# A change to a kernel

A Trainium2 kernel in raw Bass. Each change is traced through the code before it is run; then its result is given, and at the end why.

## The inputs

The reference program's inputs, by name, type and shape:

~~~text
x: float32 [16, 128, 256]
ctx_2048: float32 [16, 128, 256]
L0_attn_Wq: float32 [256, 256]
L0_attn_bq: float32 [256]
L0_attn_Wk: float32 [64, 256]
L0_attn_bk: float32 [64]
L0_attn_Wv: float32 [64, 256]
L0_attn_bv: float32 [64]
L0_attn_Wo: float32 [256, 256]
L0_attn_bo: float32 [256]
L0_attn_q_gain: float32 [16]
L0_xattn_time_decay: float32 [256]
L0_xattn_time_first: float32 [256]
L0_ffn_up_weight: float32 [1024, 256]
L0_ffn_down_weight: float32 [256, 1024]
L0_ffn_up_scale: float32 [1024]
L0_ffn_down_scale: float32 [256]
L0_ffn_output_scale: float32 [1]
~~~

## The kernel

This version passes the check below. Parts that the changes do not touch are left out, as marked.

~~~python
from contextlib import ExitStack
import numpy as np
import concourse.bass as bass
from concourse import mybir
ALU = mybir.AluOpType
ACT = mybir.ActivationFunctionType
F32 = mybir.dt.float32
F16 = mybir.dt.float16
BF16 = mybir.dt.bfloat16
I32 = mybir.dt.int32
AX_X = mybir.AxisListType.X
B, S, D = 16, 128, 256
H, KVH = 16, 4
HD = D // H
KVD = KVH * HD
NQK = H + KVH
DFF = 1024
T = 2
PAIRS = B // T
NC = D // 128
NJ = DFF // 128
E = D + 2 * KVD
REP = H // KVH
VW = 32
MASKED = -1e30
BLOCKS = NQK // 2
QBLOCKS = H // 2
RMS_EPS = 1.1920929e-07
LN_EPS = 1e-5
LN_MAX = float(D) ** 0.5
# ... lines 31 to 34 left out
def active(p):
    return not isinstance(p, int) or 0 <= p < PAIRS
def build(nc, x, xT, ctxT, wqkv, bqkv, gains, wo, bo, decay_in, first_in, up, down, up_s, down_s, out_s,
          rope_cos, rope_sin, ident_in, out):
    with ExitStack() as ctx:
        def sb(name, shape, dt=F32):
            return ctx.enter_context(nc.sbuf_tensor(name, shape, dt))
        def sem(name):
            return ctx.enter_context(nc.semaphore(name))
        bank = [ctx.enter_context(nc.psum_tensor(f"bank{n}", [128, 512], F32)) for n in range(8)]
        ring = [bank[6], bank[7]]
        wqkv_sb = sb("wqkv_sb", [128, NC, E])
        wo_sb = sb("wo_sb", [128, NC, D])
# ... lines 48 to 50 left out
        bo_b = sb("bo_b", [128, D])
        dsc_b = sb("dsc_b", [128, D])
# ... lines 53 to 55 left out
        id_f = sb("id_f", [128, 128])
        id_h = sb("id_h", [128, 128], F16)
        id_b = sb("id_b", [128, 128], BF16)
        mask_f = sb("mask_f", [128, REP, S])
        mask_sb = sb("mask_sb", [128, REP, S], BF16)
        up_f = sb("up_f", [128, NC, DFF])
        up_sb = sb("up_sb", [128, NC, DFF], F16)
        dn_f = sb("dn_f", [128, NJ, D])
        dn_sb = sb("dn_sb", [128, NJ, D], BF16)
# ... lines 65 to 74 left out
        dec_sb = sb("dec_sb", [128, 2, NC, T, S])
        half_neg = sb("half_neg", [128, T * NQK])
        ln_max = sb("ln_max", [128, 1])
        xT_sb = sb("xT_sb", [128, NC, T, S])
        x_sb = sb("x_sb", [128, T, D])
        ctxT_sb = sb("ctxT_sb", [128, NC, T, S])
        xb_sb = sb("xb_sb", [128, T, D])
        qk = sb("qk", [128, T * NQK, HD])
        v_new = sb("v_new", [128, T, KVH, HD])
        v_sb = sb("v_sb", [128, T, KVH, VW])
# ... lines 85 to 92 left out
        rscale = sb("rscale", [128, T * NQK])
        rope_a = sb("rope_a", [128, T * NQK, HD])
        rope_b = sb("rope_b", [128, T * NQK, HD])
        rot = sb("rot", [128, T * NQK, HD])
        qn = sb("qn", [128, T * NQK, HD])
        stack = sb("stack", [128, T, NQK, 4, HD], F16)
        qT_sb = sb("qT_sb", [128, T, QBLOCKS, 128], F16)
        kT_sb = sb("kT_sb", [128, T, 2, 128], F16)
        probs = sb("probs", [128, KVH, REP, 128])
        prec = sb("prec", [128, T, H])
        att_un = sb("att_un", [128, T, REP, S])
        att = sb("att", [128, T, H, HD])
        attT_sb = sb("attT_sb", [128, NC, T, 128])
        r1 = sb("r1", [128, T, D])
        x1 = sb("x1", [128, T, D])
        stats = [sb(f"stats{n}", [128, T, 6]) for n in range(3)]
        mv = [sb(f"mv{n}", [128, T, 2]) for n in range(3)]
        veps = [sb(f"veps{n}", [128, T]) for n in range(3)]
        rstd = [sb(f"rstd{n}", [128, T]) for n in range(3)]
        ke = sb("ke", [128, 2, NC, T, S])
# ... lines 113 to 122 stand in the diff
        x2_keep = sb("x2_keep", [128, T, D])
        x2hi = sb("x2hi", [128, NC, T, S], F16)
        x2lo = sb("x2lo", [128, NC, T, S], F16)
        hid = sb("hid", [128, NJ, T * S])
        hid_hi = sb("hid_hi", [128, NJ, T * S], F16)
        hid_lo = sb("hid_lo", [128, NJ, T * S], F16)
        o3 = sb("o3", [128, T, D])
        r3 = sb("r3", [128, T, D])
        outb = sb("outb", [128, T, D])
        names = dict(
# ... lines 133 to 143 stand in the diff
        project_in = sem("project_in")
        norm_in = sem("norm_in")
        params_in = sem("params_in")
        ffn_in = sem("ffn_in")
# ... lines 148 to 151 left out
        def done(eng, name, p, k=None):
            eng.wait_ge(sems[name], p * names[name] + (names[name] if k is None else k))
        def freed(eng, name, p, back=1, k=None):
            if not (isinstance(p, int) and p < back):
                done(eng, name, p - back, k)
# ... lines 157 to 162 left out
        consts = [(id_f[:], ident_in), (wo_sb[:], wo), (tdec[:], decay_in), (tfirst[:], first_in), (ups_sb[:], up_s),
# ... lines 164 to 178 left out
        def _(sp):
# ... lines 180 to 190 left out
            def step(i):
# ... lines 192 to 197 left out
                if active(i - 3):
                    done(sp, "x2_done", i - 3)
                    freed(sp, "r3_done", i - 3)
                    sp.dma_start(x2_keep[:], x2[:]).then_inc(sems["kept"], 16)
                if active(i - 4):
                    done(sp, "out_done", i - 4)
                    sp.dma_start(out[i - 4], outb[:]).then_inc(sems["stored"], 16)
# ... lines 205 to 213 left out
            sp.wait_ge(sems["stored"], 16 * PAIRS)
        @block.tensor
        def _(pe):
            pe.wait_ge(project_in, PROJECT_IN)
            def heads_to_rows(p):
                done(pe, "stack_done", p)
                freed(pe, "z_done", p, 2)
                for t in range(T):
                    for b in range(2):
                        mm = nc.tensor.transpose(bank[5].bitcast(F16)[:, (2 * t + b) * 128:(2 * t + b + 1) * 128],
                                                 stack[:, t, H + 2 * b:H + 2 * b + 2, :, :].rearrange("p h r d -> p (h r d)"),
# ... lines 225 to 271 stand in the diff
                    mm = nc.tensor.transpose(bank[4 - 2 * t][:, j * 128:(j + 1) * 128], att_un[:, t, j, :], id_f[:])
                mm.then_inc(sems["un_tr"], 1)
            def project(p):
                done(pe, "xT_in", p)
                for t in range(T):
                    if not first(p):
                        done(pe, f"q{t}_out", p - 1)
                    for c in range(NC):
                        mm = nc.tensor.matmul(bank[3 * t][:, 0:E], xT_sb[:, c, t, :], wqkv_sb[:, c, :],
                                              start=(c == 0), stop=(c == NC - 1))
                    mm.then_inc(sems["qkv_mm"], 1)
            def attention_to_channels(p):
                done(pe, "att_done", p)
                a = att[:].rearrange("p t h d -> p t (h d)")
                for c in range(NC):
                    for t in range(T):
                        mm = nc.tensor.transpose(bank[4][:, (2 * c + t) * 128:(2 * c + t + 1) * 128],
                                                 a[:, t, c * 128:(c + 1) * 128], id_f[:])
                mm.then_inc(sems["attT_tr"], 1)
            def project_out(p):
                done(pe, "attT_out", p)
                for t in range(T):
                    for c in range(NC):
# ... lines 295 to 318 stand in the diff
                    j = 2 * n + s
# ... lines 320 to 326 stand in the diff
                            m += 1
                mm.then_inc(sems["up_mm"], 1)
            def x1_to_channels(p, i):
                done(pe, "x1_done", p)
                if active(i - 1):
                    done(pe, "kT_out", i - 1)
                else:
                    freed(pe, "z_done", p)
                for c in range(NC):
                    for t in range(T):
                        mm = nc.tensor.transpose(bank[5][:, (2 * c + t) * 128:(2 * c + t + 1) * 128],
                                                 x1[:, t, c * 128:(c + 1) * 128], id_f[:])
                mm.then_inc(sems["x1T_tr"], 1)
            def x2_to_channels(p, i):
                done(pe, "x2_done", p)
                if active(i - 2):
                    done(pe, "attT_out", i - 2)
                else:
                    freed(pe, "x2lo_done", p)
                for c in range(NC):
                    for t in range(T):
                        mm = nc.tensor.transpose(bank[4][:, (2 * c + t) * 128:(2 * c + t + 1) * 128],
                                                 x2[:, t, c * 128:(c + 1) * 128], id_f[:])
# ... lines 350 to 356 stand in the diff
                        done(pe, "hidlo_done", p, j // 2 + 1)
                    for m, part in enumerate((hid_hi, hid_lo)):
                        mm = nc.tensor.matmul(bank[1][:, t * D:(t + 1) * D], part[:, j, t * S:(t + 1) * S],
                                              dn_sb[:, j, :], start=(j == 0 and m == 0),
                                              stop=(j == NJ - 1 and m == 1))
                mm.then_inc(sems["dn_mm"], 1)
            def step(i):
# ... lines 364 to 367 left out
                    pe.wait_ge(signs_done, 1 + NJ)
                if active(i - 1):
                    heads_to_rows(i - 1)
                if active(i - 3):
# ... lines 372 to 403 stand in the diff
        @block.scalar
        def _(act):
            nc.scalar.preload_act_table_set("natural_log_exp_and_others")
            def mixer_constants():
                act.wait_ge(params_in, PARAMS)
                nc.scalar.activation(tdec2[:], tdec[:], ACT.Exp).then_inc(setup_act, 1)
                act.wait_ge(setup_act, 1)
                nc.scalar.activation(tdec[:], tdec2[:], ACT.Exp, scale=-1.0).then_inc(setup_act, 1)
                act.wait_ge(setup_dve, MIXER_IN + 2)
                nc.scalar.activation(e_state[:], u_pos[:], ACT.Exp, scale=-1.0).then_inc(setup_act, 1)
                nc.scalar.activation(e_now[:], u_neg[:], ACT.Exp).then_inc(setup_act, 1)
# ... lines 415 to 418 left out
            def to_rows(p):
                done(act, "kT_tr", p)
                freed(act, "scores_mm", p)
                nc.scalar.activation(kT_sb[:], bank[5].bitcast(F16)[:, 0:512].rearrange("p (t b s) -> p t b s", t=T, b=2),
                                     ACT.Copy).then_inc(sems["kT_out"], 1)
# ... lines 424 to 457 stand in the diff
                nc.scalar.activation(hid_hi[:, 2 * n:2 * n + 2], hid[:, 2 * n:2 * n + 2], ACT.Copy)\
                    .then_inc(sems["hidhi_done"], 1)
            def step(i):
                if active(i - 1):
                    to_rows(i - 1)
                if active(i - 3):
                    done(act, "x2T_tr", i - 3)
                    freed(act, "up_mm", i - 3)
                    nc.scalar.activation(x2hi[:].rearrange("p c t s -> p (c t s)"), bank[4][:], ACT.Copy)\
                        .then_inc(sems["x2hi_done"], 1)
                if active(i - 2):
                    done(act, "x1T_tr", i - 2)
                    freed(act, "ratio_done", i - 2)
                    for c in range(NC):
                        nc.scalar.activation(ke[:, 1, c], bank[5][:, c * T * S:(c + 1) * T * S]
# ... lines 473 to 489 stand in the diff
                    done(act, "ln_rms", i)
# ... lines 491 to 514 stand in the diff
                    else:
                        act.wait_ge(consts_done, 8)
# ... lines 517 to 531 stand in the diff
                if isinstance(i, int) and i == 1:
                    signs()
            pipeline(act, step)
        @block.gpsimd
        def _(pool):
            nc.gpsimd.memset(half_neg[:], -0.5).then_inc(consts_done, 1)
            nc.gpsimd.memset(ln_max[:], -LN_MAX).then_inc(consts_done, 1)
            nc.gpsimd.memset(v_sb[:], 1.0).then_inc(consts_done, 1)
            pool.wait_ge(params_in, PARAMS)
            nc.gpsimd.tensor_copy(id_h[:], id_f[:]).then_inc(consts_done, 1)
            nc.gpsimd.tensor_copy(id_b[:], id_f[:]).then_inc(consts_done, 1)
            nc.gpsimd.memset(mask_f[:], 0.0).then_inc(consts_done, 1)
            pool.wait_ge(consts_done, 6)
            nc.gpsimd.affine_select(out=mask_f[:], in_=mask_f[:], compare_op=ALU.is_ge, fill=pool.to_reg(MASKED),
                                    base=0, pattern=[[0, REP], [1, S]], channel_multiplier=-1).then_inc(consts_done, 1)
            pool.wait_ge(consts_done, 7)
            nc.gpsimd.tensor_copy(mask_sb[:], mask_f[:]).then_inc(consts_done, 1)
            pool.wait_ge(consts_done, 8)
            def inverse_root(n, p):
                done(pool, f"ag{n + 1}", p)
                alone(pool)
                nc.gpsimd.tensor_scalar(veps[n][:], mv[n][:, :, 1], LN_EPS, 1.0, ALU.add, ALU.mult)\
                    .then_inc(sems[f"ve{n + 1}"], 1)
                done(pool, f"ve{n + 1}", p)
                nc.gpsimd.tensor_tensor(rstd[n][:], veps[n][:], half_neg[:, 0:T], ALU.pow)\
                    .then_inc(sems[f"rs{n + 1}"], 1)
            def rope_products(p):
# ... lines 559 to 565 stand in the diff
                for to, of in ((0, half), (half, 0)):
                    s = sin_sb[:, to:to + half].unsqueeze(1).to_broadcast([128, T * NQK, half])
                    nc.gpsimd.tensor_tensor(rope_b[:, :, to:to + half], qk[:, :, of:of + half], s, ALU.mult)\
                        .then_inc(sems["rope_done"], 1)
            def step(i):
                if active(i - 2):
                    inverse_root(0, i - 2)
# ... lines 573 to 577 left out
                    nc.gpsimd.tensor_tensor(ke[:, 0], ke[:, 1], ctxT_sb[:], ALU.mult).then_inc(sems["kv_done"], 1)
                    done(pool, "kv_done", p)
                    freed(pool, "ratio_done", p)
                    for c in range(NC):
                        alone(pool)
                        nc.gpsimd.tensor_scalar(now[:, :, c].rearrange("p a t s -> p a (t s)"),
# ... lines 584 to 607 stand in the diff
        def _(dve):
            dve.wait_ge(project_in, PROJECT_IN)
            def gains_constants():
                nc.vector.memset(gain_b[:], -0.5).then_inc(setup_dve, 1)
                dve.wait_ge(norm_in, NORM_IN)
                dve.wait_ge(setup_dve, 1)
                nc.vector.tensor_scalar(gain_b[:, :, 0:H], gain_in[:], -0.5 * HD ** -0.5, None, ALU.mult)\
                    .then_inc(setup_dve, 1)
                dve.wait_ge(setup_dve, 2)
            def mixer_constants():
# ... lines 618 to 626 left out
                nc.vector.tensor_scalar(dsc_b[:], dsc_b[:], osc_b[:, 0:1], None, ALU.mult).then_inc(setup_dve, 1)
                dve.wait_ge(setup_act, 2)
                dve.wait_ge(setup_dve, MIXER_IN + 7)
                for c in range(NC):
                    nc.vector.tensor_scalar(dec_sb[:, :, c].rearrange("p a t s -> p a (t s)"),
                                            dec_sb[:, :, c].rearrange("p a t s -> p a (t s)"),
                                            tdec[:, c:c + 1], None, ALU.mult).then_inc(setup_dve, 1)
# ... lines 634 to 636 left out
            def attend_norm(p, t):
                done(dve, "un_tr", p, t + 1)
                o = bank[4 - 2 * t][:].rearrange("p (j g d) -> p j g d", j=REP, g=KVH)
                nc.vector.reciprocal(prec[:, t].rearrange("p (j g) -> p j g", j=REP), o[:, :, :, HD])\
                    .then_inc(sems["prec_done"], 1)
                done(dve, "prec_done", p, t + 1)
                freed(dve, "attT_tr", p)
                nc.vector.tensor_tensor(att[:, t].rearrange("p (g j) d -> p j g d", g=KVH), o[:, :, :, 0:HD],
                                        prec[:, t].rearrange("p (j g) -> p j g", j=REP).unsqueeze(3)
                                        .to_broadcast([128, REP, KVH, HD]), ALU.mult).then_inc(sems["att_done"], 1)
            def moments(n, p, rows):
                for t in range(T):
                    nc.vector.bn_stats(stats[n][:, t], rows[:, t, :]).then_inc(sems[f"bn{n + 1}"], 1)
                for t in range(T):
                    done(dve, f"bn{n + 1}", p, t + 1)
                    alone(dve)
                    nc.vector.bn_aggr(mv[n][:, t], stats[n][:, t]).then_inc(sems[f"ag{n + 1}"], 1)
            def normed(n, p, rows, to, name):
                done(dve, f"rs{n + 1}", p)
                for t in range(T):
                    nc.vector.tensor_scalar(to[:, t], rows[:, t, :], mv[n][:, t, 0:1], rstd[n][:, t:t + 1],
                                            ALU.subtract, ALU.mult).then_inc(sems[name], 1)
            W = NC * T * S
            def scan(p):
                done(dve, "now_done", p)
                nc.vector.tensor_tensor_scan(state[:, 1:2 * W + 1], dec_sb[:].rearrange("p a c t s -> p (a c t s)"),
                                             ke[:].rearrange("p a c t s -> p (a c t s)"), 0.0, ALU.mult, ALU.add)\
                    .then_inc(sems["scan_done"], 1)
            def mix(p):
                done(dve, "scan_done", p)
                nc.vector.tensor_copy(state[:, 0:2 * W].rearrange("p (n s) -> p n s", s=S)[:, :, 0:1],
                                      ke[:].rearrange("p a c t s -> p (a c t) s")[:, :, 0:1]).then_inc(sems["fix_done"], 1)
                done(dve, "fix_done", p)
                for c in range(NC):
                    nc.vector.scalar_tensor_tensor(
                        ratio[:, :, c].rearrange("p a t s -> p a (t s)"),
                        state[:, 0:2 * W].rearrange("p (a c n) -> p a c n", a=2, c=NC)[:, :, c, :],
                        e_state[:, c:c + 1], now[:, :, c].rearrange("p a t s -> p a (t s)"),
                        ALU.mult, ALU.add).then_inc(sems["ratio_done"], 1)
            def down_weights():
                dve.wait_ge(setup_act, 5)
                for j in range(NJ):
                    nc.vector.tensor_scalar(dn_sb[:, j], dn_f[:, j], ups_pow[:, j:j + 1], None, ALU.mult)\
                        .then_inc(signs_done, 1)
            def newton_rms(p):
                done(dve, "y0_done", p)
                nc.vector.tensor_tensor(ysq[:], y0[:], y0[:], ALU.mult).then_inc(sems["ysq_done"], 1)
                done(dve, "ysq_done", p)
                nc.vector.tensor_tensor(vy[:], ysq[:], msq[:], ALU.mult).then_inc(sems["vy_done"], 1)
                done(dve, "vy_done", p)
                nc.vector.scalar_tensor_tensor(ny0[:], vy[:], 3.0, y0[:], ALU.subtract, ALU.mult)\
                    .then_inc(sems["ny0_done"], 1)
                done(dve, "ny0_done", p)
                nc.vector.tensor_tensor(rscale[:], ny0[:], gain_b[:].rearrange("p t h -> p (t h)"), ALU.mult)\
                    .then_inc(sems["rscale_done"], 1)
            def low_bits(p, ns):
                for n in ns:
                    done(dve, "hidhi_done", p, n + 1)
                    nc.vector.tensor_tensor(hid_lo[:, 2 * n:2 * n + 2], hid[:, 2 * n:2 * n + 2],
                                            hid_hi[:, 2 * n:2 * n + 2], ALU.subtract).then_inc(sems["hidlo_done"], 1)
            def fill_stack(p):
                done(dve, "hi_done", p)
                nc.vector.tensor_tensor(stack[:, :, :, 1, :].rearrange("p t h d -> p (t h) d"), qn[:],
                                        stack[:, :, :, 0, :].rearrange("p t h d -> p (t h) d"), ALU.subtract)\
                    .then_inc(sems["lo_done"], 1)
                done(dve, "lo_done", p)
                nc.vector.tensor_copy(stack[:, :, 0:H, 2:4, :].rearrange("p t h r d -> p t h (r d)"),
                                      stack[:, :, 0:H, 0:2, :].rearrange("p t h r d -> p t h (r d)"))\
                    .then_inc(sems["stack_done"], 1)
# ... lines 706 to 712 stand in the diff
                if active(i - 2):
                    p = i - 2
                    done(dve, "wo_mm", p)
                    done(dve, "xb_done", p)
                    nc.vector.tensor_tensor(r1[:].rearrange("p t d -> p (t d)"), bank[2][:],
                                            xb_sb[:].rearrange("p t d -> p (t d)"), ALU.add).then_inc(sems["r1_done"], 1)
                    done(dve, "r1_done", p)
                    moments(0, p, r1)
                if active(i - 1):
                    p = i - 1
                    done(dve, "qT_tr", p, 1)
                    freed(dve, "scores_mm", p)
                    nc.vector.tensor_copy(qT_sb[:, 1].rearrange("p b s -> p (b s)"), bank[3].bitcast(F16)[:])\
                        .then_inc(sems["q1_out"], 1)
                if active(i - 2):
                    freed(dve, "x1T_tr", i - 2)
                    normed(0, i - 2, r1, x1, "x1_done")
                if active(i - 3):
                    done(dve, "x2hi_done", i - 3)
                    nc.vector.tensor_tensor(x2lo[:].rearrange("p c t s -> p (c t s)"), bank[4][:],
                                            x2hi[:].rearrange("p c t s -> p (c t s)"), ALU.subtract)\
                        .then_inc(sems["x2lo_done"], 1)
                if active(i - 4):
                    p = i - 4
                    done(dve, "dn_mm", p)
                    freed(dve, "r3_done", p)
# ... lines 739 to 746 stand in the diff
                        ins = nc.vector.tensor_tensor(qk[:, t * NQK:(t + 1) * NQK, :].rearrange("p h d -> p (h d)"),
                                                      bank[3 * t][:, 0:NQK * HD], bqk_b[:, 0:NQK * HD], ALU.add)
                    ins.then_inc(sems["qk_out"], 1)
                    freed(dve, "v_ready", i)
                    for t in range(T):
                        ins = nc.vector.tensor_tensor(v_new[:, t],
                                                      bank[3 * t][:, NQK * HD:E].rearrange("p (g d) -> p g d", g=KVH),
# ... lines 754 to 811 stand in the diff
                    down_weights()
            pipeline(dve, step)
def kernel(x, ctx_2048, L0_attn_Wq, L0_attn_bq, L0_attn_Wk, L0_attn_bk, L0_attn_Wv, L0_attn_bv, L0_attn_Wo,
# ... lines 815 to 821 left out
    wq = a(L0_attn_Wq).reshape(H, HD, D)[order].reshape(D, D)
    bq = a(L0_attn_bq).reshape(H, HD)[order].reshape(D)
    def chunked(w):
        return np.ascontiguousarray(w.reshape(-1, 128, w.shape[1]).transpose(1, 0, 2))
    def to_channels(v):
        return np.ascontiguousarray(a(v).reshape(PAIRS, T, S, NC, 128).transpose(0, 4, 3, 1, 2))
    inv_freq = (np.float32(1.0) / np.float32(10000.0) ** (np.arange(0, HD, 2, dtype=np.float32) / np.float32(HD)))
    freqs = np.outer(np.arange(S, dtype=np.float32), inv_freq.astype(np.float32)).astype(np.float32)
    cos, sin = np.cos(freqs), np.sin(freqs)
    arrays = {
        "x": np.ascontiguousarray(a(x).reshape(PAIRS, T, S, D).transpose(0, 2, 1, 3)),
# ... lines 833 to 852 left out
    result = nc.dram_tensor("out_dram", (PAIRS, S, T, D), F32, kind="ExternalOutput").ap()
# ... lines 854 to 856 left out
    return np.ascontiguousarray(got.reshape(PAIRS, S, T, D).transpose(0, 2, 1, 3)).reshape(B, S, D)
~~~

## The check

Each version is built for the chip and then run in the instruction-level simulator with its race detector on. The run must end, and the outputs must be finite and agree with the reference within bounds. A version can fail by a data race, a semaphore race, a deadlock, NaN or inf, wrong values, a read of memory that it has not written, or a refusal by the build. The simulator fills memory that was never written with NaN and refuses most reads of bytes that still belong to an earlier tile.

## Change 1, to the kernel above

~~~diff
--- before.py
+++ after.py
@@ -113,10 +113,7 @@
         state = sb("state", [128, 2 * NC * T * S + 2])
         now = sb("now", [128, 2, NC, T, S])
         ratio = sb("ratio", [128, 2, NC, T, S])
-        lnden = sb("lnden", [128, NC, T, S])
-        rec0 = sb("rec0", [128, NC, T, S])
-        newt = sb("newt", [128, NC, T, S])
-        nrec = sb("nrec", [128, NC, T, S])
+        rec = sb("rec", [128, NC, T, S])
         ny = sb("ny", [128, NC, T, S])
         zT = sb("zT", [128, NC, T, S])
         x2 = sb("x2", [128, T, D])
@@ -133,11 +130,11 @@
             xT_in=16, x_in=16, ctx_in=16, stored=16,
             qkv_mm=2, kT_tr=1, qT_tr=2, scores_mm=8, pv_mm=8, attT_tr=1, wo_mm=1, x1T_tr=1, zT_tr=1,
             x2T_tr=1, un_out=2, un_tr=2, up_mm=4, dn_mm=2,
-            qk_out=1, v_out=1, sq_done=1, ssum_done=1, msq_done=1, rinv_done=1, rscale_done=1, rope_done=3, v_ready=1, ln_rms=1, y0_done=1, ysq_done=1, vy_done=1, ny0_done=1,
+            qk_out=1, v_out=1, sq_done=1, ssum_done=1, msq_done=1, rscale_done=1, rope_done=3, v_ready=1, ln_rms=1, y0_done=1, ysq_done=1, vy_done=1, ny0_done=1,
             rot_done=1, qn_done=1, hi_done=1, lo_done=1, stack_done=3, kT_out=1, q0_out=1, q1_out=1,
             probs_done=8, prec_done=2, att_done=2, attT_out=1, xb_done=1, r1_done=1, bn1=2, ag1=2, ve1=1,
             rs1=1, x1_done=2, ek_done=2, kv_done=1, now_done=2, scan_done=1, fix_done=1, ratio_done=2,
-            ln_done=1, rec0_done=1, newt_done=1, nrec_done=1, ny_done=1, z_done=1, bn2=2, ag2=2, ve2=1,
+            rec_done=1, ny_done=1, z_done=1, bn2=2, ag2=2, ve2=1,
             rs2=1, x2_done=2, kept=16, x2hi_done=1, x2lo_done=1, hid_done=8, hidhi_done=4, hidlo_done=4,
             o3_done=1, r3_done=1, bn3=2, ag3=2, ve3=1, rs3=1, out_done=2)
         sems = {n: sem(n) for n in names}
@@ -225,47 +222,40 @@
                                                  id_h[:])
                 mm.then_inc(sems["kT_tr"], 1)
                 for t in (1, 0):
-                    if t == 0:
-                        freed(pe, "x2_done", p, 2)
+                    freed(pe, "hid_done", p, 3, k=6 + 2 * t)
                     for b in range(QBLOCKS):
                         mm = nc.tensor.transpose(bank[3 * t].bitcast(F16)[:, b * 128:(b + 1) * 128],
                                                  stack[:, t, 2 * b:2 * b + 2, :, :].rearrange("p h r d -> p (h r d)"),
                                                  id_h[:])
                     mm.then_inc(sems["qT_tr"], 1)
-            def attend(p, t):
-                for g in range(KVH + 2):
-                    if g < KVH:
-                        n = t * KVH + g
-                        if n == 0:
-                            done(pe, "kT_out", p)
-                            done(pe, "v_ready", p)
-                        if g == 0:
-                            done(pe, f"q{t}_out", p)
-                        if g >= 2:
-                            done(pe, "probs_done", p, n - 1)
-                        elif t == 0:
-                            freed(pe, "hid_done", p, 3, k=6 + 2 * g)
-                        elif active(p - 2):
-                            done(pe, "hid_done", p - 2, 2 + 2 * g)
-                        else:
-                            done(pe, "probs_done", p, n - 1)
-                        r = 64 * (g % 2)
-                        nc.tensor.matmul(ring[n % 2][:], kT_sb[r:r + 64, t, g // 2, :],
-                                         qT_sb[r:r + 64, t, 4 * (g // 2):4 * (g // 2) + 4, :].rearrange("p a b -> p (a b)"),
-                                         start=True, stop=False)
-                        nc.tensor.matmul(ring[n % 2][:], id_b[:], mask_sb[:].rearrange("p j s -> p (j s)"),
-                                         start=False, stop=True).then_inc(sems["scores_mm"], 1)
-                    if g >= 2:
-                        n = t * KVH + g - 2
-                        if n == 0:
-                            freed(pe, "x2lo_done", p, 2)
-                        elif n == KVH:
-                            freed(pe, "r1_done", p)
-                        done(pe, "probs_done", p, n + 1)
-                        r = VW * (g - 2)
-                        nc.tensor.matmul(bank[4 - 2 * t][r:r + VW, :], v_sb[:, t, g - 2, :],
-                                         probs[:, g - 2].rearrange("p j s -> p (j s)"),
-                                         start=True, stop=True).then_inc(sems["pv_mm"], 1)
+            def scores(p, n):
+                t, g = n // KVH, n % KVH
+                if n == 0:
+                    done(pe, "kT_out", p)
+                if g == 0:
+                    done(pe, f"q{t}_out", p)
+                if n >= 2:
+                    done(pe, "probs_done", p, n - 1)
+                else:
+                    freed(pe, "probs_done", p, k=T * KVH - 1 + n)
+                r = 64 * (g % 2)
+                nc.tensor.matmul(ring[n % 2][:], kT_sb[r:r + 64, t, g // 2, :],
+                                 qT_sb[r:r + 64, t, 4 * (g // 2):4 * (g // 2) + 4, :].rearrange("p a b -> p (a b)"),
+                                 start=True, stop=False)
+                nc.tensor.matmul(ring[n % 2][:], id_b[:], mask_sb[:].rearrange("p j s -> p (j s)"),
+                                 start=False, stop=True).then_inc(sems["scores_mm"], 1)
+            def products(p, n):
+                t, g = n // KVH, n % KVH
+                if n == 0:
+                    done(pe, "v_ready", p)
+                    freed(pe, "x2lo_done", p, 2)
+                elif n == KVH:
+                    freed(pe, "r1_done", p)
+                done(pe, "probs_done", p, n + 1)
+                r = VW * g
+                nc.tensor.matmul(bank[4 - 2 * t][r:r + VW, :], v_sb[:, t, g, :],
+                                 probs[:, g].rearrange("p j s -> p (j s)"),
+                                 start=True, stop=True).then_inc(sems["pv_mm"], 1)
             def attention_to_tokens(p, t):
                 done(pe, "un_out", p, t + 1)
                 for j in range(REP):
@@ -295,24 +285,23 @@
                         mm = nc.tensor.matmul(bank[2][:, t * D:(t + 1) * D], attT_sb[:, c, t, :], wo_sb[:, c, :],
                                               start=(c == 0), stop=(c == NC - 1))
                 mm.then_inc(sems["wo_mm"], 1)
-            def mixed_to_tokens(p, i):
+            def mixed_to_tokens(p):
                 done(pe, "z_done", p)
-                if active(i):
-                    done(pe, "v_out", i)
-                elif active(i - 1):
-                    done(pe, "q0_out", i - 1)
+                freed(pe, "o3_done", p, 2)
                 for t in range(T):
                     for c in range(NC):
-                        mm = nc.tensor.transpose(bank[0][:, t * D + c * 128:t * D + (c + 1) * 128], zT[:, c, t, :], id_f[:])
+                        mm = nc.tensor.transpose(bank[1][:, t * D + c * 128:t * D + (c + 1) * 128], zT[:, c, t, :], id_f[:])
                 mm.then_inc(sems["zT_tr"], 1)
             def ffn_up(p, i, n):
                 if n == 0:
                     done(pe, "x2hi_done", p)
                     done(pe, "x2lo_done", p)
-                if active(i - 1):
-                    done(pe, "probs_done", i - 1, KVH * (n // 2) + 3 + n % 2)
-                elif n >= 2:
+                if n >= 2:
                     done(pe, "hid_done", p, 2 * (n - 1))
+                elif active(i):
+                    done(pe, "v_out", i)
+                elif active(i - 1):
+                    done(pe, f"q{n}_out", i - 1)
                 else:
                     freed(pe, "hid_done", p, k=2 * (n + 3))
                 for s in range(2):
@@ -320,7 +309,7 @@
                     m = 0
                     for c in range(NC):
                         for part in (x2hi, x2lo):
-                            mm = nc.tensor.matmul(ring[n % 2][:, s * T * S:(s + 1) * T * S],
+                            mm = nc.tensor.matmul(bank[3 * (n % 2)][:, s * T * S:(s + 1) * T * S],
                                                   up_sb[:, c, j * 128:(j + 1) * 128],
                                                   part[:, c, :, :].rearrange("p t s -> p (t s)"),
                                                   start=(m == 0), stop=(m == 2 * NC - 1))
@@ -350,7 +339,10 @@
                 mm.then_inc(sems["x2T_tr"], 1)
             def ffn_down(p, t):
                 if t == 0:
-                    freed(pe, "o3_done", p)
+                    if active(p + 1):
+                        done(pe, "x2_done", p + 1)
+                    else:
+                        freed(pe, "o3_done", p)
                 for j in range(NJ):
                     if t == 0 and j % 2 == 0:
                         done(pe, "hidhi_done", p, j // 2 + 1)
@@ -372,32 +364,41 @@
                     x2_to_channels(i - 3, i)
                 if active(i - 4):
                     ffn_down(i - 4, 0)
+                    ffn_down(i - 4, 1)
                 if active(i - 2):
                     x1_to_channels(i - 2, i)
-                if active(i - 4):
-                    ffn_down(i - 4, 1)
+                if active(i - 1):
+                    scores(i - 1, 0)
+                    scores(i - 1, 1)
                 if active(i):
                     project(i)
                 if active(i - 1):
-                    attend(i - 1, 0)
+                    for n in range(4):
+                        scores(i - 1, n + 2)
+                        products(i - 1, n)
                 if active(i - 3):
                     ffn_up(i - 3, i, 0)
+                if active(i - 1):
+                    scores(i - 1, 6)
+                    products(i - 1, 4)
+                    attention_to_tokens(i - 1, 0)
+                    scores(i - 1, 7)
+                    products(i - 1, 5)
+                if active(i - 3):
                     ffn_up(i - 3, i, 1)
                 if active(i - 1):
-                    attention_to_tokens(i - 1, 0)
-                    attend(i - 1, 1)
+                    products(i - 1, 6)
+                    products(i - 1, 7)
                 if active(i - 3):
                     ffn_up(i - 3, i, 2)
                 if active(i - 1):
                     attention_to_tokens(i - 1, 1)
                 if active(i - 3):
                     ffn_up(i - 3, i, 3)
-                if active(i - 2):
-                    if active(i - 1):
-                        attention_to_channels(i - 1)
-                    mixed_to_tokens(i - 2, i)
-                elif active(i - 1):
+                if active(i - 1):
                     attention_to_channels(i - 1)
+                if active(i - 2):
+                    mixed_to_tokens(i - 2)
                 if active(i - 1):
                     project_out(i - 1)
             pipeline(pe, step)
@@ -424,34 +425,27 @@
                 done(act, "qT_tr", p)
                 nc.scalar.activation(qT_sb[:, 0], bank[0].bitcast(F16)[:].rearrange("p (b s) -> p b s", b=QBLOCKS),
                                      ACT.Copy).then_inc(sems["q0_out"], 1)
-            def exps(p, t, gs):
-                for g in gs:
-                    n = t * KVH + g
+            def exps(p, *ns):
+                for n in ns:
                     done(act, "scores_mm", p, n + 1)
                     if n >= KVH:
                         done(act, "pv_mm", p, n - KVH + 1)
                     else:
                         freed(act, "pv_mm", p, k=n + KVH + 1)
-                    nc.scalar.activation(probs[:, g].rearrange("p a b -> p (a b)"), ring[n % 2][:], ACT.Exp)\
+                    nc.scalar.activation(probs[:, n % KVH].rearrange("p a b -> p (a b)"), ring[n % 2][:], ACT.Exp)\
                         .then_inc(sems["probs_done"], 1)
             def take_products(p, t):
                 done(act, "pv_mm", p, KVH * (t + 1))
                 freed(act, "un_tr", p, k=t + 1)
                 nc.scalar.activation(att_un[:, t].rearrange("p j s -> p (j s)"), bank[4 - 2 * t][:], ACT.Copy)\
                     .then_inc(sems["un_out"], 1)
-            def reciprocal_guess(p):
-                done(act, "ratio_done", p)
-                nc.scalar.activation(lnden[:], ratio[:, 1], ACT.Ln).then_inc(sems["ln_done"], 1)
-                done(act, "ln_done", p)
-                freed(act, "nrec_done", p)
-                nc.scalar.activation(rec0[:], lnden[:], ACT.Exp, scale=-1.0).then_inc(sems["rec0_done"], 1)
             def relu(p, n):
                 if n == 0:
                     freed(act, "hidlo_done", p)
                     freed(act, "dn_mm", p)
                 done(act, "up_mm", p, n + 1)
                 for j in (2 * n, 2 * n + 1):
-                    nc.scalar.activation(hid[:, j, :], ring[n % 2][:, (j % 2) * T * S:(j % 2 + 1) * T * S],
+                    nc.scalar.activation(hid[:, j, :], bank[3 * (n % 2)][:, (j % 2) * T * S:(j % 2 + 1) * T * S],
                                          ACT.Relu, scale=ups_man[:, j:j + 1]).then_inc(sems["hid_done"], 1)
             def high_bits(p, n):
                 done(act, "hid_done", p, 2 * n + 2)
@@ -473,17 +467,14 @@
                                              .rearrange("p (t s) -> p t s", t=T), ACT.Exp, bias=ln_max[:, 0:1])\
                             .then_inc(sems["ek_done"], 1)
                 if active(i - 1):
-                    exps(i - 1, 0, (0, 1))
+                    exps(i - 1, 0, 1, 2)
                 if active(i):
                     done(act, "qk_out", i)
                     freed(act, "ssum_done", i)
                     nc.scalar.activation(sq[:], qk[:], ACT.Square).then_inc(sems["sq_done"], 1)
                 if active(i - 1):
-                    exps(i - 1, 0, (2,))
-                if active(i - 1):
-                    exps(i - 1, 0, (3,))
-                if active(i - 2):
-                    reciprocal_guess(i - 2)
+                    exps(i - 1, 3, 4, 5)
+                    take_products(i - 1, 0)
                 if active(i):
                     done(act, "msq_done", i)
                     nc.scalar.activation(lnms[:], msq[:], ACT.Ln).then_inc(sems["ln_rms"], 1)
@@ -491,24 +482,30 @@
                     freed(act, "ny0_done", i)
                     nc.scalar.activation(y0[:], lnms[:], ACT.Exp, scale=-0.5).then_inc(sems["y0_done"], 1)
                 if active(i - 1):
-                    take_products(i - 1, 0)
+                    exps(i - 1, 6)
                 if active(i - 3):
                     relu(i - 3, 0)
+                if active(i - 1):
+                    exps(i - 1, 7)
+                if active(i - 3):
                     relu(i - 3, 1)
-                if active(i - 1):
-                    exps(i - 1, 1, (0, 1, 2))
-                if active(i - 3):
-                    high_bits(i - 3, 0)
-                if active(i - 1):
-                    exps(i - 1, 1, (3,))
-                if active(i - 3):
-                    high_bits(i - 3, 1)
                 if active(i):
                     done(act, "qn_done", i)
                     nc.scalar.activation(stack[:, :, :, 0, :].rearrange("p t h d -> p (t h) d"), qn[:], ACT.Copy)\
                         .then_inc(sems["hi_done"], 1)
                 if active(i - 1):
                     take_products(i - 1, 1)
+                if active(i - 3):
+                    high_bits(i - 3, 0)
+                    relu(i - 3, 2)
+                    high_bits(i - 3, 1)
+                if active(i - 1):
+                    done(act, "attT_tr", i - 1)
+                    freed(act, "wo_mm", i - 1)
+                    nc.scalar.activation(attT_sb[:].rearrange("p c t s -> p (c t s)"), bank[4][:], ACT.Copy)\
+                        .then_inc(sems["attT_out"], 1)
+                if active(i - 3):
+                    relu(i - 3, 3)
                 if active(i):
                     if active(i - 1):
                         done(act, "pv_mm", i - 1)
@@ -517,15 +514,7 @@
                     done(act, "v_out", i)
                     nc.scalar.activation(v_sb[:, :, :, 0:HD], v_new[:], ACT.Copy).then_inc(sems["v_ready"], 1)
                 if active(i - 3):
-                    relu(i - 3, 2)
                     high_bits(i - 3, 2)
-                if active(i - 1):
-                    done(act, "attT_tr", i - 1)
-                    freed(act, "wo_mm", i - 1)
-                    nc.scalar.activation(attT_sb[:].rearrange("p c t s -> p (c t s)"), bank[4][:], ACT.Copy)\
-                        .then_inc(sems["attT_out"], 1)
-                if active(i - 3):
-                    relu(i - 3, 3)
                     high_bits(i - 3, 3)
                 if isinstance(i, int) and i == 0:
                     mixer_constants()
@@ -559,7 +548,7 @@
                 if first(p):
                     pool.wait_ge(norm_in, NORM_IN)
                 done(pool, "qk_out", p)
-                freed(pool, "rot_done", p)
+                freed(pool, "qn_done", p)
                 half = HD // 2
                 c = cos_sb[:].unsqueeze(1).to_broadcast([128, T * NQK, HD])
                 nc.gpsimd.tensor_tensor(rope_a[:], qk[:], c, ALU.mult).then_inc(sems["rope_done"], 1)
@@ -584,24 +573,20 @@
                                                 ke[:, :, c].rearrange("p a t s -> p a (t s)"),
                                                 e_now[:, c:c + 1], 1.0, ALU.mult, ALU.mult).then_inc(sems["now_done"], 1)
                 if active(i - 4):
-                    done(pool, "o3_done", i - 4)
-                    done(pool, "kept", i - 4)
-                    nc.gpsimd.tensor_tensor(r3[:], o3[:], x2_keep[:], ALU.add).then_inc(sems["r3_done"], 1)
+                    inverse_root(2, i - 4)
                 if active(i):
                     rope_products(i)
-                if active(i - 4):
-                    inverse_root(2, i - 4)
-                if active(i - 2):
-                    done(pool, "rec0_done", i - 2)
-                    nc.gpsimd.tensor_tensor(newt[:], ratio[:, 1], rec0[:], ALU.mult).then_inc(sems["newt_done"], 1)
+                    done(pool, "rope_done", i)
+                    nc.gpsimd.tensor_tensor(rot[:], rope_a[:], rope_b[:], ALU.add).then_inc(sems["rot_done"], 1)
+                if active(i - 2):
+                    done(pool, "rec_done", i - 2)
+                    nc.gpsimd.tensor_tensor(ny[:], ratio[:, 0], rec[:], ALU.mult).then_inc(sems["ny_done"], 1)
                 if active(i - 1):
                     done(pool, "x_in", i - 1)
                     freed(pool, "r1_done", i - 1)
                     nc.gpsimd.tensor_tensor(xb_sb[:], x_sb[:], bo_b[:].unsqueeze(1).to_broadcast([128, T, D]), ALU.add)\
                         .then_inc(sems["xb_done"], 1)
                 if active(i - 2):
-                    done(pool, "nrec_done", i - 2)
-                    nc.gpsimd.tensor_tensor(ny[:], ratio[:, 0], nrec[:], ALU.mult).then_inc(sems["ny_done"], 1)
                     inverse_root(1, i - 2)
             pipeline(pool, step)
         @block.vector
@@ -706,7 +691,7 @@
                 for to, of in ((2, 1), (3, 0)):
                     nc.vector.tensor_copy(stack[:, :, H:NQK, to, :], stack[:, :, H:NQK, of, :])\
                         .then_inc(sems["stack_done"], 1)
-            z = bank[0][:].rearrange("p (t d) -> p t d", t=T)
+            z = bank[1][:].rearrange("p (t d) -> p t d", t=T)
             def step(i):
                 if isinstance(i, int) and i == 0:
                     gains_constants()
@@ -739,8 +724,11 @@
                     nc.vector.tensor_tensor(o3[:], bank[1][:].rearrange("p (t d) -> p t d", t=T),
                                             dsc_b[:].unsqueeze(1).to_broadcast([128, T, D]), ALU.mult)\
                         .then_inc(sems["o3_done"], 1)
-                if active(i - 2):
-                    scan(i - 2)
+                    done(dve, "o3_done", p)
+                    done(dve, "kept", p)
+                    nc.vector.tensor_tensor(r3[:], o3[:], x2_keep[:], ALU.add).then_inc(sems["r3_done"], 1)
+                    done(dve, "r3_done", p)
+                    moments(2, p, r3)
                 if active(i):
                     done(dve, "qkv_mm", i)
                     for t in range(T):
@@ -754,58 +742,55 @@
                                                       bqk_b[:, NQK * HD:E].rearrange("p (g d) -> p g d", g=KVH), ALU.add)
                     ins.then_inc(sems["v_out"], 1)
                 if active(i - 2):
-                    mix(i - 2)
+                    scan(i - 2)
                 if active(i):
                     done(dve, "sq_done", i)
                     nc.vector.tensor_reduce(ssum[:], sq[:], AX_X, ALU.add).then_inc(sems["ssum_done"], 1)
                     done(dve, "ssum_done", i)
                     nc.vector.tensor_scalar(msq[:], ssum[:], 1.0 / HD, RMS_EPS, ALU.mult, ALU.add)\
                         .then_inc(sems["msq_done"], 1)
+                if active(i - 2):
+                    mix(i - 2)
+                    done(dve, "ratio_done", i - 2)
+                    nc.vector.reciprocal(rec[:], ratio[:, 1]).then_inc(sems["rec_done"], 1)
+                if active(i):
+                    newton_rms(i)
                 if active(i - 4):
-                    done(dve, "r3_done", i - 4)
-                    moments(2, i - 4, r3)
-                if active(i):
-                    newton_rms(i)
-                if active(i - 2):
-                    p = i - 2
-                    done(dve, "newt_done", p)
-                    nc.vector.scalar_tensor_tensor(nrec[:], newt[:], 2.0, rec0[:], ALU.subtract, ALU.mult)\
-                        .then_inc(sems["nrec_done"], 1)
-                if active(i):
-                    done(dve, "rope_done", i)
-                    nc.vector.tensor_tensor(rot[:], rope_a[:], rope_b[:], ALU.add).then_inc(sems["rot_done"], 1)
+                    freed(dve, "stored", i - 4)
+                    normed(2, i - 4, r3, outb, "out_done")
+                if active(i - 1):
+                    attend_norm(i - 1, 0)
+                if active(i):
+                    done(dve, "rscale_done", i)
                     done(dve, "rot_done", i)
                     nc.vector.tensor_tensor(qn[:], rot[:], rscale[:].unsqueeze(2).to_broadcast([128, T * NQK, HD]),
                                             ALU.mult).then_inc(sems["qn_done"], 1)
-                if active(i - 4):
-                    freed(dve, "stored", i - 4)
-                    normed(2, i - 4, r3, outb, "out_done")
-                if active(i - 1):
-                    attend_norm(i - 1, 0)
-                if active(i - 3):
-                    low_bits(i - 3, (0, 1))
                 if active(i - 2):
                     p = i - 2
                     done(dve, "ny_done", p)
                     freed(dve, "zT_tr", p)
                     nc.vector.tensor_tensor(zT[:].rearrange("p c t s -> p (c t s)"), bank[5][:],
-                                            ny[:].rearrange("p c t s -> p (c t s)"), ALU.subtract)\
+                                            ny[:].rearrange("p c t s -> p (c t s)"), ALU.add)\
                         .then_inc(sems["z_done"], 1)
                 if active(i):
                     fill_stack(i)
+                if active(i - 3):
+                    low_bits(i - 3, (0,))
                 if active(i - 1):
                     attend_norm(i - 1, 1)
                 if active(i - 3):
-                    low_bits(i - 3, (2,))
+                    low_bits(i - 3, (1,))
                 if active(i - 2):
                     done(dve, "zT_tr", i - 2)
                     moments(1, i - 2, z)
                 if active(i - 3):
-                    low_bits(i - 3, (3,))
+                    low_bits(i - 3, (2,))
                 if active(i - 2):
                     freed(dve, "x2T_tr", i - 2)
                     freed(dve, "kept", i - 2)
                     normed(1, i - 2, z, x2, "x2_done")
+                if active(i - 3):
+                    low_bits(i - 3, (3,))
                 if isinstance(i, int) and i == 0:
                     mixer_constants()
                 if isinstance(i, int) and i == 1:
~~~

### Trace

1. Hunks, in order.
- Buffers: `lnden, rec0, newt, nrec` go, `rec` [128, NC, T, S] arrives.
- Semaphores: `rinv_done` and the four guess names go, `rec_done` arrives.
- PE attention: `attend` splits into `scores` (ring banks 6, 7) and `products` (banks 4, 2). `heads_to_rows` now waits on `hid_done`.
- `mixed_to_tokens`: bank 0 becomes bank 1. `ffn_up`: ring becomes banks 0 and 3. `ffn_down`: new wait on `x2_done`.
- PE, ACT and DVE step orders are rearranged, and `exps` takes counts.
- Pool: `rot` moves in, `r3` moves out, `ny` reads `rec`.
- DVE: `r3` and `reciprocal` move in, `z` views bank 1, `zT` uses add.

2. Arithmetic. Formerly `nrec = (newt - 2) * rec0`, a negative reciprocal, and `zT` subtracted `ny`. Now `rec` is positive and `zT` adds `ny`. The sum is the same. The new VectorE `reciprocal` reads SBUF `ratio[:, 1]`, 512 fp32 values, after `done(dve, "ratio_done", i - 2)`. Legal and written before it is read.

3. `rec`, `ny` and `ratio` reuse. May DVE overwrite `ratio` or `rec` for pair i-2 while Pool still reads those of i-3? In step i-1 DVE passed `done(dve, "ny_done", p)` with p = i-3 before `zT`, so Pool's reads are over. Pool overwrites `ny` after `rec_done(i-2)`; it had also passed `ag2(i-3)`, which follows `zT_tr(i-3)`, hence `z_done(i-3)`. Closed.

4. `rot` on Pool. The three `rope_done` increments are waited by `done(pool, "rope_done", i)` before the add, so Pool's unsynchronised cores, against which the Trainium skill's GPSIMD page warns, are covered. `freed(pool, "qn_done", p)` covers DVE's read of the old `rot`, and implies the old `rot` add has finished with `rope_a` and `rope_b`. Does `qk` lose its protection because DVE no longer waits `rope_done`? DVE waits `rot_done(i-1)` before `qn(i-1)`, and that increment follows all three `rope_done`. Closed. `qn` also waits `rscale_done`.

5. `r3` on DVE. `done o3_done`, `done kept`, add, `done r3_done`, `moments`. At i = 4, `kept` must be 16; SP issues it in step 3 after `x2_done(0)`, which DVE produces in step 2. SP's next copy waits `r3_done(i-4)`, which precedes DVE's `x2` write that waits `kept(i-3)`. No cycle in the printed lines. `mv[2]` is rewritten only after `normed(2, i-5)` waited `rs3`.

6. Bank 1. Transposes `z(i-2)` wait `o3_done(i-4)`, so the `ffn_down(i-4)` result has been read. Must `z(i-3)` also be finished? PE passed `x2_done(i-3)` in `x2_to_channels` in the same step. At i = 2 the bank is unused; at i = 3 `freed(..., 2)` is skipped for p = 1 but `x2_to_channels(0)` waited `x2_done(0)`. `ffn_down(i-4)` waits `x2_done(p + 1)`, i.e. i-3, the last reader of `z`. At p = 7 the else arm waits `o3_done(6)`, while `z(7)` was cleared in step 10 by `ffn_down(6)`. Closed.

7. Banks 0 and 3. Order within step i: qT(i-1), project(i), up 0..3 of i-3.
- qT t = 0 waits `hid_done(i-4)` at 6, t = 1 at 8. Relu n = 2 (bank 0) ends at 6 and n = 3 (bank 3) at 8. Matches.
- project waits `q0_out`, `q1_out` of i-1.
- up 0 and 1 wait `v_out(i)`, which follows both banks' `qk` and `v_new` reads on DVE's queue, whose completion is FIFO.
- up 2 waits `hid_done` 2, up 3 waits 4: relu 0 and 1. Matches.
- i = 8: `q0_out(7)` and `q1_out(7)`. i = 9 and 10: `hid_done(p-1)` at 6 and 8. Matches.

8. Ring 6 and 7. `scores` n = 0 waits last pair's `probs_done` 7 (exp 6, same bank), n = 1 waits 8. n >= 2 waits n-1, which is exp n-2. All bank-exact. `probs` slots: exp n >= 4 waits `pv_mm` n-3; n < 4 waits the previous pair's n+5. Exact.

9. Scores no longer wait `v_ready` first. Was that ordering `mask_sb` and `id_b` against Pool? The PE constants wait, if any, is in lines left out. Still, `kT_out(0)` follows `stack_done(0)`, `qn_done(0)`, `rot_done(0)`, and Pool issued rope only after `pool.wait_ge(consts_done, 8)`. So both constants are written. `products` n = 0 keeps `v_ready`.

10. Banks 4, 2, 5. `products(0)` waits `x2lo_done(i-3)`; at i = 2, where no x2 exists, `project_out(0)` already waited `attT_out(0)`. `products(4)` waits `r1_done(i-2)`. The four products write separate 32-partition quadrants with `start=True`, so no open group is cleared. `take_products` waits counts 4 and 8. Bank 5: kT waits `z_done(i-3)`, x1T waits `kT_out(i-1)`. Closed.

11. Deadlock, a middle step. PE: scores 0 and 1 need only `to_rows`. project needs `q1_out`, which DVE gives before `o3`.
- ACT exps 0..2 need scores 2, issued after project, which needs `probs_done` 1. No loop.
- sq needs `qk_out`; DVE before it needs `dn_mm(i-4)`, and both `ffn_down` halves precede project.
- ACT exps 3, 4, 5 need scores 5 and `pv_mm` 2; PE's loop at n = 3 asks `probs_done` 4, met by exp 3. Then `take_products(0)` needs `pv_mm` 4.
- PE up 0, scores 6 (probs 5), products 4, un 0 (`un_out` 1), scores 7 (probs 6): all earlier on ACT.
- ACT Ln waits `msq`; DVE needs scan, Pool `now`, and sq, with no later PE item.

12. Tail of the step. Exp 6 needs scores 7 in count; relu 0 needs up 0; exp 7 needs scores 8; relu 1 needs up 1, which precedes products 6 and 7. ACT then waits `qn_done(i)`: DVE needs `y0_done`, `rs3`, `un_tr` 1 and `rot_done`, all earlier. `hi_done` frees `fill_stack`; `take_products(1)` needs products 7, issued. DVE `low_bits(0)` needs `hidhi_done` 1, directly after it on ACT. attend 1 needs `un_tr` 2, after up 2, which needs only relu 0. ACT's `attT_out` needs `att_done` 2 and up 3, which needs relu 1. `low_bits` 1 needs `hidhi_done` 2, which on ACT comes behind relu 2 and so needs up 2. `z` moments need PE's `mixed_to_tokens`; `zT` needs `ny_done` from `rec`. Pool order `rot`, `ny`, `xb`, `inverse_root(1)` follows DVE's order. No cycle. The bodies of `alone` and SP's loads are left out.

13. Removed waits and names. No printed line uses `newt_done`, `nrec_done`, `rec0_done`, `ln_done` or `rinv_done` any more. `r3_done` and `rot_done` each have one incrementing engine, so no mixed increments. SBUF shrinks by three buffers.

14. Weighing. No fault was found. The riskiest new access is the bank 1 sharing between `z` and `ffn_down`, closed by `done(pe, "x2_done", p + 1)` and `freed(pe, "o3_done", p, 2)`. The next is `ffn_up` in banks 0 and 3, closed by `v_out` and the `hid_done` counts 6 and 8. The residual risk lies in the left-out lines. The forecast is a pass.

Verdict before the run: it passes the check (chance of passing: 86 in 100).

### Result

The version passed the check.

## Why change 1 passed

A near version failed with a data race:

~~~text
RaceCondition: Single-core race (core 0)
READ(rscale) without proper synchronization with prior op WRITE(rscale) which is DVE instruction #12, but this READ is only synchronized with DVE instructions through #11.
Prior Instruction I-2285 : DVE TensorTensor wait:S[ny0_done]>=1 out=[dt.float32@rscale_set:[[40, 128], [1, 40]]] in=[dt.float32@ny0_set:[[40, 128], [1, 40]], dt.float32@gain_b_set:[[40, 128], [1, 40]]] op=AluOpType.mult  update:S[rscale_done]++1
[cut]
~~~

From that version to this one:

~~~diff
--- before.py
+++ after.py
@@ -762,4 +762,5 @@
                     attend_norm(i - 1, 0)
                 if active(i):
+                    done(dve, "rscale_done", i)
                     done(dve, "rot_done", i)
                     nc.vector.tensor_tensor(qn[:], rot[:], rscale[:].unsqueeze(2).to_broadcast([128, T * NQK, HD]),
~~~

The weak place is `rscale`. `newton_rms` writes it on DVE, and the `qn` multiply reads it on the same engine. In the kernel before the change, DVE also computed `rot` after `newton_rms`, so `done(dve, "rot_done", i)` waited on a later DVE instruction and covered `rscale` too. The change moves that add to Pool. `rot_done` then orders only `rot` and proves nothing about DVE's earlier write.

`done(dve, "rscale_done", i)` restores the order. The near version lacks exactly this line. Its message says the read of `rscale` is synchronized "only ... through #11", while the writer is #12, whose wait `S[ny0_done]>=1` fits pair 0. The reader is cut from the message; it is likely the `qn` multiply. At i = 0 the `active(i - 4)` and `active(i - 1)` blocks between writer and reader are empty. From i = 1 on, `attend_norm` waits on `prec_done`, a later DVE instruction, which likely covers `rscale` as well.

The deciding rule is that a VectorE read after a VectorE write needs a semaphore wait from which that write's completion follows, or an explicit drain. The message reports the missing wait, and the Trainium skill's VectorE page states it: the DRAIN does not make such a read safe. The near version on a chip: not run.

The trace in hindsight. Step 4 touches the deciding line with "`qn` also waits `rscale_done`", but does not say that moving `rot` to Pool is what makes it necessary. Step 13 lists removed names without noticing that DVE's own `rot_done` had covered `rscale`. Step 14 puts the main risk in bank 1, which the run shows only to be clean in the simulator. The recounts hold: `probs_done` 7 and 8 for `scores` 0 and 1, `hid_done` 6 and 8, `pv_mm` n-3 and n+5. Step 12 left the bodies of `alone` and the SP loads open, and step 9 the PE constants wait; the pass settles these for the simulator.

To carry over. When a producer moves from one engine to another, check which other operands of the consumer were ordered only by the wait on that producer; a VectorE read of an earlier VectorE result then needs another wait that covers that result, or an explicit drain.
